# A change to a kernel

A Trainium2 kernel in raw Bass. Each change is traced through the code before it is run; then its result is given, and at the end why.

## The inputs

The reference program's inputs, by name, type and shape:

~~~text
x: float32 [12500, 64]
src: int32 [200000]
dst: int32 [200000]
edge_attr_64: float32 [200000, 64]
edge_weight1: float32 [200000, 1]
L0_gnn_We1: float32 [64, 64]
L0_gnn_be1: float32 [64]
L0_gnn_We2: float32 [64, 64]
L0_gnn_be2: float32 [64]
L0_gnn_Wn1: float32 [128, 128]
L0_gnn_bn1: float32 [128]
L0_gnn_Wn2: float32 [128, 64]
L0_gnn_bn2: float32 [64]
L0_gnn_Ws1: float32 [64, 64]
L0_gnn_bs1: float32 [64]
L0_gnn_Ws2: float32 [64, 64]
L0_gnn_bs2: float32 [64]
~~~

## The kernel

This version passes the check below. Parts that the changes do not touch are left out, as marked.

~~~python
from contextlib import ExitStack
import numpy as np
import concourse.bass as bass
from concourse import mybir
from concourse.alu_op_type import AluOpType as ALU
F32 = mybir.dt.float32
BF16 = mybir.dt.bfloat16
I32 = mybir.dt.int32
U8 = mybir.dt.uint8
ACT = mybir.ActivationFunctionType
AX_X = mybir.AxisListType.X
LN2 = float(np.log(2.0))
P = 128
PAIR = 2 * P
QUAD = 2 * PAIR
HALF = 64
W = 46
RING = 4
ARING = 16
EPS = 1e-5
SHARES = 2
SOON = 2
BRING = 8
ROWS0 = 32
ROWS_EVERY = 16
ROWS_N = 23
ROWS_BEFORE = 22
ROWS_TURN = (16,) * 8
ROWS_FIRST = tuple(sum(ROWS_TURN[:n]) for n in range(len(ROWS_TURN)))
IN_RANGE = "windows' places are the least of N - W and of destinations, which are nodes"
IN_X = "sources are nodes"
def reached(i, n):
    return not isinstance(i, int) or i >= n
def steps(eng, first, last, peel, unroll, body, tail=0):
    start = first + peel
    assert start % unroll == 0
    stop = start + max(0, (last - tail - start) // unroll * unroll)
    for i in range(first, min(start, last)):
        body(i, i % unroll)
    if stop > start:
        with eng.Fori(start, stop - unroll + 1, unroll) as base:
            for u in range(unroll):
                body(base + u, u)
    for i in range(stop, last):
        body(i, i % unroll)
def per_ring(i, u, ring, count):
    if isinstance(i, int):
        return count * (i // ring + 1)
    return (i - u + ring) * (count // ring)
def gnn_layer(nc, x, src, dst, edge_attr, dist, We1, be1, We2, be2, Wn1, bn1, Wn2, bn2,
              Ws1, bs1, Ws2, bs2, out):
    N, D = x.shape
    E = src.shape[0]
    F = 2 * D
    assert D == 64 and F == P and N > P
    PB = 125
    GN = 4 * PB
    NG = N // GN
    NB = 4 * NG
    assert NG * GN == N
    X_GROUPS = [0, 2, 8, 14, 20, NG]
    NS = len(X_GROUPS) - 1
    SB = -(-N // P)
    SB += SB % 2
    NQ = -(-E // QUAD)
    FULL = E // QUAD
    REM = E - FULL * QUAD
    REMP = REM - PAIR
    assert FULL == NQ - 1 and REMP > 0 and PAIR % REMP == 0 and REMP % 64 == 0
    NT = 4 * NQ
    RG = -(-NQ // P)
    RL = NQ - (RG - 1) * P
    assert RG > 1 and RL > 1
    ROW_QUADS = [ROWS0 + ROWS_EVERY * i for i in range(ROWS_N)]
    assert sum(ROWS_TURN) == P and all(n % 4 == 0 for n in ROWS_TURN) and 2 * len(ROWS_TURN) == ROWS_EVERY
    assert ROWS0 % 2 == 0 and ROWS0 >= ROWS_EVERY and ROW_QUADS[-1] < NQ - 4
    STEPS = 8
    NODE0 = 206
    BACK = 4
    EARLY = NG - 3
    TAIL0 = NODE0 + STEPS * EARLY
    assert NODE0 % 2 == 0 and EARLY % 2 == 0 and TAIL0 + STEPS < NQ < TAIL0 + STEPS + 3
    SHARE0 = 4
    SHARE1 = SHARE0 + 4 * (NG - SHARES)
    LATE = 16
    assert SHARES == 2 and SHARE0 % 4 == 0 and SHARE1 % ARING == 0 and SHARE1 < NODE0
    def group_at(s):
        return EARLY + (s - TAIL0) // STEPS, (s - TAIL0) % STEPS
    def rows_of(g):
        return P if g < RG - 1 else RL
    with ExitStack() as ctx:
        ctx.enter_context(nc.allow_non_contiguous_dma(reason="small tables"))
        def sb(name, shape, dt=F32):
            return ctx.enter_context(nc.sbuf_tensor(name, shape, dt))
        def sem(name):
            return ctx.enter_context(nc.semaphore(name))
        rel_tab = nc.dram_tensor("rel_tab", (2, RG * P, PAIR), U8, kind="Internal").ap()
        b_tab = nc.dram_tensor("b_tab", (N, F), F32, kind="Internal").ap()
        w_tab = nc.dram_tensor("w_tab", (1, RG * P * 2), I32, kind="Internal").ap()
        wb_tab = nc.dram_tensor("wb_tab", (1, RG * P * 2), I32, kind="Internal").ap()
# ... lines 101 to 119 left out
        epsb = sb("epsb", [P, 1])
        be1c = sb("be1c", [P, 1])
        bn1c = sb("bn1c", [P, 1])
        bs1c = sb("bs1c", [P, 1])
        neg_b = sb("neg_b", [P, 2])
# ... lines 125 to 160 left out
        lg = sb("lg", [P, 2, QUAD + PAIR])
# ... lines 162 to 167 left out
        dst_i = rows_d[:, :, :].rearrange("p g e -> p (g e)")[:, 0:NT].bitcast(I32)
        row_at = rows_i[0:1, :, :, :].rearrange("p a g e -> p (a g e)")[:, 0:ROWS_N * P]
        gen_flat = sb("gen_flat", [P, 10 * P])
        gen_oh = gen_flat[:, 0:8 * P].rearrange("p (k t w) -> p k t w", k=2, w=P)
# ... lines 172 to 178 left out
        ps = ctx.enter_context(nc.psum_tensor("ps", [P, 8, 512], F32))
        ps_xe, ps_s = ps[:, 4, :], ps[:, 7, :]
        ps_hg = [ps[:, 6, :], ps[:, 5, :]]
        ps_t = [ps[:, 4, 0:2 * PB], ps[:, 5, 0:2 * PB]]
        ps_sh = [ps[0:PB, 0:2, 0:2 * F], ps[0:PB, 2:4, 0:2 * F]]
# ... lines 184 to 190 left out
        ps_s_end = ps[:, 4, :]
        ld_src = [sem(f"ld_src{k}") for k in range(2)]
        ld_x = [sem(f"ld_x{k}") for k in range(NS)]
        ld_soon = sem("ld_soon")
        ld_dst, ld_dist, ld_wn, ld_w, ld_bd, ld_b = (sem(n) for n in (
            "ld_dst", "ld_dist", "ld_wn", "ld_w", "ld_bd", "ld_b"))
        zeroed, rows_filled, consts, iotas, iota_f, dve_chain = (sem(n) for n in (
            "zeroed", "rows_filled", "consts", "iotas", "iota_f", "dve_chain"))
        src_rows, rel_rows, row_t, row_e = (sem(n) for n in ("src_rows", "rel_rows", "row_t", "row_e"))
        rel_ready, rel_stored, rel_begun, w_ready, w_stored, w_loaded = (sem(n) for n in (
            "rel_ready", "rel_stored", "rel_begun", "w_ready", "w_stored", "w_loaded"))
        span_ready, span_t, flag_ready = sem("span_ready"), sem("span_t"), sem("flag_ready")
        acc_zeroed, shifted, bias_mm, bias_ready = (sem(n) for n in ("acc_zeroed", "shifted", "bias_mm", "bias_ready"))
        t_mm, t_e, sh_mm, sh_act, sh_dve = (sem(n) for n in ("t_mm", "t_e", "sh_mm", "sh_act", "sh_dve"))
        sh_st = [sem(f"sh_st{k}") for k in range(SHARES)]
        xg_b, lt_mm, lt_e, ls_mm, ls_b = (sem(n) for n in ("xg_b", "lt_mm", "lt_e", "ls_mm", "ls_b"))
        s_ea = {k: sem(f"s_ea{k}") for k in range(0, RING, 2)}
        s_ga = [sem(f"s_ga{k}") for k in range(ARING)]
        s_bw = {k: sem(f"s_bw{k}") for k in range(0, BRING, 2)}
        s_rel = {k: sem(f"s_rel{k}") for k in range(0, RING, 2)}
        xe_t, xe_e, oht_b, oh_b, z_mm, n_abs, e_abs, n_exp, e_exp, z_ln, hid_b, hg_mm, gc_b, msg_b, sc_mm, flushed = (
            sem(n) for n in ("xe_t", "xe_e", "oht_b", "oh_b", "z_mm", "n_abs", "e_abs", "n_exp", "e_exp", "z_ln", "hid_b",
                             "hg_mm", "gc_b", "msg_b", "sc_mm", "flushed"))
        g_wbc, g_dst, g_idx, g_begun, g_a, g_rel, g_src = (sem(n) for n in (
            "g_wbc", "g_dst", "g_idx", "g_begun", "g_a", "g_rel", "g_src"))
        g_oh, g_mm, g_add = ([sem(f"{n}{k}") for k in range(2)] for n in ("g_oh", "g_mm", "g_add"))
        ld_row, row_ready, wb_ready, wb_stored = (sem(n) for n in ("ld_row", "row_ready", "wb_ready", "wb_stored"))
        handed = sem("handed")
        s_stage = [sem(f"s_stage{k}") for k in range(2)]
        filled, hg_set = sem("filled"), sem("hg_set")
        x_sum, x_two, xc_ready = sem("x_sum"), sem("x_two"), sem("xc_ready")
        h_mm, h_abs, h_relu, h_exp, h_ln, h_b, y_mm, y_add, y_sq, y_sum, y_out, s_out = (sem(n) for n in (
            "h_mm", "h_abs", "h_relu", "h_exp", "h_ln", "h_b", "y_mm", "y_add", "y_sq", "y_sum", "y_out", "s_out"))
        v_eps, v_ln, r_exp, r_sq, r_cor, r_ready = (sem(n) for n in ("v_eps", "v_ln", "r_exp", "r_sq", "r_cor", "r_ready"))
        block = ctx.enter_context(nc.Block())
        def row(v):
            return v.rearrange("(a f) -> a f", a=1)
        def col(v):
            return v.rearrange("(f a) -> f a", a=1)
        def general_of(eng):
            eng.wait_ge(flag_ready, 1)
            return eng.value_load(flag_i[0:1, 0:1], min_val=0, max_val=1)
        def issue_ea(eng, q, u):
            if isinstance(q, int) and q == NQ - 1:
                full = edge_attr[q * QUAD:q * QUAD + PAIR, :].rearrange("(p j) d -> p (j d)", j=2)
                eng.dma_start(ea[:, u, 0, :], full).then_inc(s_ea[u], 16)
                part = edge_attr[q * QUAD + PAIR:E, :].rearrange("(p j) d -> p (j d)", j=2)
                eng.dma_start(ea[0:REMP // 2, u, 1, :], part).then_inc(s_ea[u], 16)
            else:
                two = edge_attr[bass.ds(q * QUAD, 2 * QUAD), :]
                eng.dma_start(ea[:, u:u + 2, :, :].rearrange("p q k c -> p (q k) c"),
                              two.rearrange("(m p j) d -> p m (j d)", p=P, j=2)).then_inc(s_ea[u], 16)
        N_DST = 4
        XCOLS = 3 * RG
        @block.sync
        def _(sp):
            def load_tail(t, to, done):
                sp.dma_start(to[0:RL - 1, RG - 1, :],
                             t[(RG - 1) * P * QUAD:FULL * QUAD].rearrange("(r e) -> r e", e=QUAD)).then_inc(done, 16)
                sp.dma_start(to[RL - 1:RL, RG - 1, 0:PAIR],
                             t[FULL * QUAD:FULL * QUAD + PAIR].rearrange("(r e) -> r e", r=1)).then_inc(done, 16)
                sp.dma_start(to[RL - 1:RL, RG - 1, PAIR:QUAD].rearrange("r (k e) -> r k e", e=REMP),
                             t[FULL * QUAD + PAIR:E].rearrange("(r e) -> r e", r=1).unsqueeze(1).broadcast_to(
                                 [1, PAIR // REMP, REMP])).then_inc(done, 16)
            def head(t, g0, g1):
                return t[g0 * P * QUAD:g1 * P * QUAD].rearrange("(g p e) -> p g e", p=P, e=QUAD)
            ed = dist.rearrange("e a -> (e a)")
            sp.dma_start(srcT[:, 0:4 * SOON].rearrange("p (m j) -> p m j", j=2),
                         src[0:SOON * QUAD].rearrange("(m p j) -> p m j", p=P, j=2)).then_inc(ld_soon, 16)
            sp.dma_start(rows_i[:, 0, 0:1, :], head(src, 0, 1)).then_inc(ld_src[0], 16)
            sp.dma_start(rows_i[:, 1, 0:RG - 1, :], head(dst, 0, RG - 1)).then_inc(ld_dst, 16)
            sp.wait_ge(rows_filled, 1)
            load_tail(dst, rows_i[:, 1], ld_dst)
            def load_ea(q, u):
                if reached(q, RING):
                    sp.wait_ge(xe_t, q - (RING - 2))
                issue_ea(sp, q, u)
            def load_rel(q, u):
                if reached(q, RING):
                    sp.wait_ge(oht_b, q - (RING - 2))
                    sp.sem_inc(rel_begun, 1)
                sp.dma_start(relb[:, u:u + 2, :].rearrange("p q e -> p (q e)"),
                             rel_tab[:, bass.ds(q, 2), :].rearrange("k q e -> k (q e)").unsqueeze(1).broadcast_to(
                                 [2, HALF, 2 * PAIR])).then_inc(s_rel[u], 16)
            def load_bw(q, v, firsts):
                if reached(q, BRING):
                    sp.wait_ge(z_mm, q - (BRING - 2))
                for n, first in enumerate(firsts):
                    sp.dma_start(bw[n % 2 * HALF:n % 2 * HALF + W, v + n // 2, :].bitcast(U8),
                                 b_bytes[bass.ds(first, W * F * 4)].rearrange("(r b) -> r b", b=F * 4)).then_inc(s_bw[v], 16)
            def load_rows(q):
                i, turn = divmod(q - (ROWS0 - ROWS_BEFORE), ROWS_EVERY)
                turn //= 2
                if not (q >= ROWS0 - ROWS_BEFORE and i < ROWS_N):
                    return
                if i == 0 and turn == 0:
                    sp.wait_ge(row_ready, 1)
                if i >= 2 and turn == 0:
                    sp.wait_ge(xe_t, ROW_QUADS[i - 2] + 1)
                first, n = ROWS_FIRST[turn], ROWS_TURN[turn]
                _, places = nc.values_load_multi_w_load_instructions(
                    row_at[:, i * P + first:i * P + first + n], engines=(mybir.EngineType.SP,), min_val=0,
                    max_val=(N - 1) * D * 4, skip_runtime_bounds_check_because=IN_X)
                for r, place in enumerate(places):
                    sp.dma_start(stage[first + r:first + r + 1, i % 2, :].bitcast(U8),
                                 x_bytes[bass.ds(place, D * 4)].rearrange("(r b) -> r b", r=1)).then_inc(s_stage[i % 2], 16)
            def hand_rows(q):
                i = (q - (ROWS0 - 4)) // ROWS_EVERY
                if (q - (ROWS0 - 4)) % ROWS_EVERY or not 0 <= i < ROWS_N:
                    return
                quad = ROW_QUADS[i]
                sp.wait_ge(s_stage[i % 2], P * 16 * (i // 2 + 1))
                sp.wait_ge(xe_t, quad - (ARING - 1))
                sp.dma_start(ga[:, quad % ARING, 1, 1, :], stage[:, i % 2, :]).then_inc(handed, 16)
            def load_x(n):
                some = slice(X_GROUPS[n], X_GROUPS[n + 1])
                sp.dma_start(xs[0:PB, :, :].rearrange("p (g b) d -> p g (b d)", b=4)[:, some, :],
                             x.rearrange("(g p b) d -> p g (b d)", p=PB, b=4)[:, some, :]).then_inc(ld_x[n], 16)
# ... lines 309 to 315 left out
            def store_share(g, slot):
                if isinstance(g, int) and g < SHARES:
                    sp.wait_ge(sh_act, g + 1)
                    sp.wait_ge(sh_dve, g + 1)
                else:
                    sp.wait_ge(ls_b, (g - SHARES) * 4 + 4)
                sp.dma_start(b_tab[bass.ds(g * GN, GN), :].rearrange("(p b) f -> p (b f)", b=4),
                             share[0:PB, slot, :, :].rearrange("p b f -> p (b f)")).then_inc(sh_st[slot], 16)
            def share_stored(half, slot):
                sp.wait_ge(sh_st[slot], half * 16 + 16)
# ... lines 326 to 331 left out
            def fast_step(q, v):
                if v % 2:
                    return
                u = v % RING
                n = 1 if isinstance(q, int) and q == NQ - 1 else 2
                _, firsts = nc.values_load_multi_w_load_instructions(
                    wb_all[0:1, bass.ds(q * 2, 2 * n)], engines=(mybir.EngineType.SP,), min_val=0, max_val=(N - W) * F * 4,
                    skip_runtime_bounds_check_because=IN_RANGE)
                load_rel(q, u)
                load_bw(q, v, firsts)
                load_rows(q)
                hand_rows(q)
            def general_step(q, u):
                if reached(q, 1):
                    sp.wait_ge(g_a, q * 128)
                sp.wait_ge(g_dst, 3)
                sp.wait_ge(ld_soon, 16)
                sp.dma_start(gen_idx[:, 0:4], srcT[:, bass.ds(q * 4, 4)]).then_inc(g_idx, 16)
                sp.dma_start(gen_idx[:, 4:8], dst_i[:, bass.ds(q * 4, 4)]).then_inc(g_idx, 16)
                if u % 2 == 0 and reached(q, RING):
                    load_ea(q, u)
            def store(g):
                sp.wait_ge(y_out, g + 1)
                rows = out[bass.ds(g * GN, GN), :].rearrange("(p b) d -> p (b d)", b=4)
                sp.dma_start(rows, xs[0:PB, bass.ds(g * 4, 4), :].rearrange("p b d -> p (b d)")).then_inc(s_out, 16)
            general = general_of(sp)
            with sp.If(general):
                sp.wait_ge(g_src, 1)
                sp.dma_start(w_bc, w_tab[:, 0:NQ * 2].broadcast_to([P, NQ * 2])).then_inc(g_wbc, 16)
                for n in range(1, NS):
                    load_x(n)
                steps(sp, 0, NQ, RING, RING, general_step, tail=1)
                with sp.Fori(0, EARLY) as g:
                    store(g)
            with sp.Else():
                sp.wait_ge(row_e, XCOLS)
                sp.dma_start(row_at.rearrange("p (i e) -> p i e", e=P),
                             src[(ROWS0 + 1 - ROWS_EVERY) * QUAD:(ROW_QUADS[-1] + 1) * QUAD].rearrange(
                                 "(a i e) -> a i e", a=1, e=ROWS_EVERY * QUAD)[:, :, (ROWS_EVERY - 1) * QUAD + PAIR + 1:ROWS_EVERY * QUAD:2]).then_inc(ld_row, 16)
                for q in range(BRING):
                    fast_step(q, q)
                for n in range(1, NS):
                    load_x(n)
                ahead = NODE0 + STEPS
                for q in range(BRING, NQ):
                    stored, made, node = (q - 12) // 4, (q - 7) // 4, (q - (ahead + STEPS - 1)) // STEPS
                    if q % 4 == 0 and 1 <= stored < NG:
                        share_stored(stored // 2, stored % 2)
                    fast_step(q, q % BRING)
                    if q % 4 == 3 and SHARES <= made < NG:
                        store_share(made, made % 2)
# ... lines 383 to 388 left out
        def _(pool):
            pool.memset(ident[:, :], 0.0).then_inc(consts, 1)
            pool.wait_ge(consts, 1)
            pool.affine_select(out=ident[:, :], in_=ident[:, :], compare_op=ALU.not_equal, fill=1.0,
                               base=0, pattern=[[-1, P]], channel_multiplier=1).then_inc(consts, 1)
            pool.iota(iota_i[:, :], pattern=[[1, P]], base=0, channel_multiplier=0).then_inc(iotas, 1)
            pool.iota(iota_pi[:, :], pattern=[[1, 1]], base=0, channel_multiplier=1).then_inc(iotas, 1)
            def gather(to, idx, t, done, inc=16):
                pool.indirect_dma_start(to[:, t % 2, t // 2, :], None, x,
                                        bass.IndirectOffsetOnAxis(ap=idx[:, t:t + 1], axis=0)).then_inc(done, inc)
            def gather_rows(to, idx, done):
                for t in range(4):
                    gather(to, idx, t, done)
            def fast_step(q):
                if q == 0:
                    pool.wait_ge(ld_soon, 16)
                if q == SOON:
                    pool.wait_ge(row_e, 1)
                if q >= P and q % P == 0:
                    pool.wait_ge(row_e, 2 * RG + q // P + 1)
                if q >= ARING:
                    pool.wait_ge(xe_t, q - (ARING - 1))
                to, idx, done = ga[:, q % ARING], srcT[:, 4 * q:4 * q + 4], s_ga[q % ARING]
                if q in ROW_QUADS:
                    gather(to, idx, 0, done)
                    gather(to, idx, 1, done)
                    pool.wait_ge(handed, 16 * (ROW_QUADS.index(q) + 1))
                    gather(to, idx, 2, done, 32)
                else:
                    gather_rows(to, idx, done)
            def general_step(q, u):
                pool.wait_ge(g_idx, q * 32 + 32)
                if reached(q, 1):
                    pool.wait_ge(xe_t, q)
                pool.sem_inc(g_begun, 1)
                gather_rows(ga[:, 0], gen_idx[:, 0:4], g_a)
                gather_rows(ga[:, 1], gen_idx[:, 4:8], g_a)
            for q in range(ARING):
                fast_step(q)
            general = general_of(pool)
            with pool.If(general):
                for q in range(ARING):
                    pool.wait_ge(s_ga[q], 64)
                pool.wait_ge(g_src, 1)
                steps(pool, 0, NQ, RING, RING, general_step, tail=1)
            with pool.Else():
                for q in range(ARING, NQ):
                    fast_step(q)
        @block.tensor
        def _(pe):
            pe.wait_ge(consts, 2)
            def transpose_rows(k, g, n):
                rows = rows_of(g)
                if n >= 2:
                    pe.wait_ge(row_e, n - 1)
                for t in range(4):
                    first = (t // 2) * PAIR + t % 2
                    mm = pe.transpose(ps[:, 6 + n % 2, t * P:t * P + rows],
                                      rows_f[k][0:rows, g, first:first + PAIR - 1:2], ident[0:rows, 0:rows])
                mm.then_inc(row_t, 1)
            def turn(g):
                pe.wait_ge(ld_x[0], 16)
                for h in range(2):
                    mm = pe.transpose(ps_t[g % 2][:, h * PB:(h + 1) * PB],
                                      xs[0:PB, 4 * g + 2 * h:4 * g + 2 * h + 2, :].rearrange("p c d -> p (c d)"),
                                      ident[0:PB, 0:PB])
                mm.then_inc(t_mm, 1)
            def shares(g):
                pe.wait_ge(t_e, g + 1)
                for h in range(2):
                    for c in range(2):
                        half = slice(c * D, (c + 1) * D)
                        mm = pe.matmul(ps_sh[g % 2][:, c, h * F:(h + 1) * F], xT[half, g % 2, h, :], wn1[half, 1, :],
                                       start=True, stop=True)
                mm.then_inc(sh_mm, 1)
# ... lines 464 to 486 left out
            pe.wait_ge(shifted, 1)
            pe.matmul(ps[:, 7, 0:D], shift[:, 0, :], wn2[:, :], start=True, stop=True)
            pe.matmul(ps[:, 7, D:2 * D], shift[0:D, 1, :], we2s[:, :], start=True, stop=True)
            pe.matmul(ps[:, 7, 2 * D:3 * D], shift[0:D, 2, :], ws2[0:D, :], start=True, stop=True).then_inc(bias_mm, 1)
            pe.wait_ge(bias_ready, 1)
            pe.wait_ge(ld_bd, 16 * 4)
            for hg in ps_hg:
                mm = pe.matmul(hg, ident[:, :], bsum[:, :, :, :].rearrange("p h k d -> p (h k d)"), start=True, stop=True)
            mm.then_inc(hg_set, 1)
            pe.wait_ge(sh_act, SHARES)
            pe.wait_ge(sh_dve, SHARES)
            def transposes(q, v):
                u = v % RING
                pe.wait_ge(s_ea[u - u % 2], per_ring(q, u, RING, 16) + (16 if isinstance(q, int) and q == NQ - 1 else 0))
                pe.wait_ge(s_ga[v], per_ring(q, v, ARING, 64))
                if reached(q, 1):
                    pe.wait_ge(xe_e, q)
                for k in range(2):
                    pe.transpose(ps_xe[:, k * P:(k + 1) * P], ea[:, u, k, :], ident[:, :])
                for j in range(2):
                    mm = pe.transpose(ps_xe[:, PAIR + j * P:PAIR + (j + 1) * P],
                                      ga[:, v, j, :, :].rearrange("p k d -> p (k d)"), ident[:, :])
                mm.then_inc(xe_t, 1)
            def gates_in(u, slot):
                for j in range(2):
                    half = slice(j * D, (j + 1) * D)
                    for k in range(2):
                        mm = pe.matmul(ps[k * D:(k + 1) * D, 2 * (u % 2) + j, PAIR:PAIR + P], we1[half, :],
                                       xe[half, slot, 0, k * P:(k + 1) * P], start=True, stop=True)
                return mm
            def share_turn(s):
                pe.wait_ge(xg_b, s)
                for h in range(2):
                    mm = pe.transpose(ps_lt[:, h, :], xg[0:PB, 2 * h:2 * h + 2, :].rearrange("p c d -> p (c d)"),
                                      ident[0:PB, 0:PB])
                mm.then_inc(lt_mm, 4)
            def share_half(s, h):
                pe.wait_ge(lt_e, s - (2 * h + 1))
                for c in range(2):
                    half = slice(c * D, (c + 1) * D)
                    mm = pe.matmul(ps_lsh[:, c, :], xT[half, 0, h, :], wn1[half, 1, :], start=True, stop=True,
                                   skip_group_check=True)
                mm.then_inc(ls_mm, 2)
            def share_step(s, off):
                if off == 0:
                    share_turn(s)
                if off % 2 == 1:
                    share_half(s, off // 2)
            def front(q, v, node=None, share_off=None):
                u, b = v % RING, v % BRING
                pe.wait_ge(xe_e, q + 1)
                if reached(q, 2):
                    pe.wait_ge(hid_b, q - 1)
                pe.wait_ge(oht_b, q + 1)
                pe.wait_ge(s_bw[b - b % 2], per_ring(q, b, BRING, 64) - (32 if isinstance(q, int) and q == NQ - 1 else 0))
                for end in range(2):
                    for k in range(2):
# ... lines 544 to 550 left out
                if share_off is not None:
                    share_step(q, share_off)
                gates_in(u, u).then_inc(z_mm, 1)
            def mid(q, u, hg):
                pe.wait_ge(hid_b, q + 1)
                pe.wait_ge(filled, q + 1)
                for t in range(4):
                    pe.matmul(hg[:, t * D:(t + 1) * D], hid[:, u % 2, t * P:(t + 1) * P], wn2[:, :],
                              start=False, stop=False, skip_group_check=True)
                gates = hg[:, PAIR:2 * PAIR].rearrange("p (k j d) -> p k j d", k=2, j=2)
                for j in range(2):
                    mm = pe.matmul(gates[:, :, j, :], hid[:, u % 2, QUAD + j * P:QUAD + (j + 1) * P],
                                   we2[:, :].rearrange("p (k d) -> p k d", k=2),
                                   start=False, stop=(j == 1), skip_group_check=True)
                mm.then_inc(hg_mm, 1)
            def back(q, u, sums=ps_s):
                pe.wait_ge(oh_b, q + 1 if isinstance(q, int) and q == NQ - 1 else q + 2)
                pe.wait_ge(msg_b, q + 1)
                if reached(q, 1) and sums is ps_s:
                    pe.wait_ge(flushed, q)
                for j in range(2):
                    for k in range(2):
                        mm = pe.matmul(sums[k * D:(k + 1) * D, 0:W], msg[:, u % 2, 2 * k + j, :],
                                       oh[:, u, 2 * k + j, :], start=(j == 0), stop=(j == 1))
                mm.then_inc(sc_mm, 1)
            def node_hidden(g, hidden_units=ps_h):
                sums = acc[:, bass.ds(g * GN, GN)].rearrange("f (p b) -> f b p", b=4)
                for h in range(2):
                    for c in range(2):
                        mm = pe.matmul(hidden_units[:, c, :], ws1d[:, h, :, :].rearrange("f i d -> f (i d)"), sums[:, 2 * h + c, :],
                                       start=(h == 0), stop=(h == 1), skip_group_check=True)
                mm.then_inc(h_mm, 1)
            def node_out(g, y=ps_y):
                pe.wait_ge(h_b, g + 1)
                if reached(g, 1):
                    pe.wait_ge(y_add, g)
                for c in range(2):
                    mm = pe.matmul(y[:, c, :], hidn[:, c * PB:(c + 1) * PB],
                                   ws2d[:, :, :].rearrange("f h d -> f (h d)"), start=True, stop=True)
                mm.then_inc(y_mm, 1)
            def node_step(s, g, off):
                if off == 0:
                    pe.wait_ge(flushed, s - BACK)
                    node_hidden(g)
                if off == 3:
                    node_out(g)
# ... lines 597 to 610 left out
            def general_step(q, u):
                pe.wait_ge(s_ea[u - u % 2], per_ring(q, u, RING, 16) + (16 if isinstance(q, int) and q == NQ - 1 else 0))
                pe.wait_ge(g_a, q * 128 + 128)
                if reached(q, 1):
                    pe.wait_ge(xe_e, q)
                for k in range(2):
                    pe.transpose(ps_xe[:, k * P:(k + 1) * P], ea[:, u, k, :], ident[:, :])
                for end in range(2):
                    for j in range(2):
                        mm = pe.transpose(ps[:, 4 + end, PAIR + j * P:PAIR + (j + 1) * P],
                                          ga[:, end, j, :, :].rearrange("p k d -> p (k d)"), ident[:, :])
                mm.then_inc(xe_t, 1)
                pe.wait_ge(xe_e, q + 1)
                if reached(q, 2):
                    pe.wait_ge(hid_b, q - 1)
                for end in range(2):
                    for k in range(2):
                        half = slice(k * D, (k + 1) * D)
                        pe.matmul(ps[:, 2 * (u % 2) + k, 0:PAIR], wn1[half, end, :], xe[half, end, 1, :],
                                  start=(end == 0), stop=(end == 1), skip_group_check=True)
                gates_in(u, 0).then_inc(z_mm, 1)
                mid(q, u, ps_hg[0])
                with pe.Fori(0, SB // 2) as b:
                    for k in range(2):
                        pe.wait_ge(msg_b, q + 1)
                        pe.wait_ge(g_oh[k], q * (SB // 2) + b + 1)
                        pe.wait_ge(g_add[1 - k], q * (SB // 2) + b + 1)
# ... lines 638 to 642 left out
            with pe.If(general):
                steps(pe, 0, NQ, RING, RING, general_step, tail=1)
                pe.wait_ge(flushed, NQ)
                with pe.Fori(0, NG) as g:
                    node_hidden(g)
                    node_out(g)
            with pe.Else():
# ... lines 650 to 666 left out
                back(NQ - 3, (NQ - 3) % RING)
                pe.wait_ge(flushed, NQ - 1 - BACK)
                node_hidden(NG - 2, ps_h_end)
                mid(NQ - 1, (NQ - 1) % RING, ps_hg[(NQ - 1) % 2])
                back(NQ - 2, (NQ - 2) % RING)
                node_out(NG - 2, ps_y_end)
                back(NQ - 1, (NQ - 1) % RING, ps_s_end)
                pe.wait_ge(flushed, NQ)
                pe.wait_ge(h_relu, NG - 1)
                node_hidden(NG - 1, ps_h_end)
                node_out(NG - 1, ps_y_end)
        @block.scalar
        def _(act):
            act.preload_act_table_set("sigmoid_and_others")
            def evacuate_rows(to, g, n):
                act.wait_ge(row_t, n + 1)
                rows = rows_of(g)
                tv = to[:, 4 * P * g:4 * (P * g + rows)].rearrange("p (r t) -> p t r", t=4)
                pv = ps[:, 6 + n % 2, :].rearrange("p (t r) -> p t r", t=4)[:, :, 0:rows]
                return tv, pv
# ... lines 687 to 697 left out
            act.dma_start(we2s[:, :], We2).then_inc(ld_w, 16)
            act.dma_start(bn1c[:, :], col(bn1)).then_inc(ld_w, 16)
            for h in range(2):
                half = slice(h * D, (h + 1) * D)
                act.dma_start(be1c[half, :], col(be1)).then_inc(ld_w, 16)
                act.dma_start(bs1c[half, :], col(bs1)).then_inc(ld_w, 16)
                act.dma_start(ws1[half, :], Ws1).then_inc(ld_w, 16)
# ... lines 705 to 712 left out
            for h in range(2):
                ins = act.activation(iota_p[h * HALF:(h + 1) * HALF, :], iota_pi[h * HALF:(h + 1) * HALF, :], ACT.Copy,
                                     bias=float(-HALF * h))
            ins.then_inc(iota_f, 1)
            act.wait_ge(w_ready, 1)
# ... lines 718 to 738 left out
            for r in range(RG):
                tv, pv = evacuate_rows(cutT, r, RG + 1 + r)
                act.activation(tv, pv, ACT.Sigmoid, bias=cutb[:, 0:1], scale=-5.0).then_inc(row_e, 1)
            act.preload_act_table_set("natural_log_exp_and_others")
            for r in range(1, RG):
                tv, pv = evacuate_rows(srcT, r, 2 * RG + r)
                act.copy(tv, pv).then_inc(row_e, 1)
            act.wait_ge(ld_w, 16 * 10)
            act.wait_ge(hg_set, 1)
            def evacuate(q, u):
                act.wait_ge(xe_t, q + 1)
                if reached(q, RING):
                    act.wait_ge(z_mm, q - (RING - 1))
                act.copy(xe[:, u, :, :].rearrange("p h e -> p (h e)"), ps_xe[:, :]).then_inc(xe_e, 1)
            def sizes(q, u):
                act.wait_ge(z_mm, q + 1)
                if reached(q, 2):
                    act.wait_ge(hid_b, q - 1)
                z = ps[:, 2 * (u % 2):2 * (u % 2) + 2, :]
                act.activation(lg[:, u % 2, 0:QUAD].rearrange("p (k e) -> p k e", k=2), z[:, :, 0:PAIR],
                               ACT.Abs, bias=bn1c[:, 0:1]).then_inc(n_abs, 1)
                act.activation(lg[:, u % 2, QUAD:QUAD + PAIR].rearrange("p (j e) -> p j e", j=2), z[:, :, PAIR:PAIR + P],
                               ACT.Abs, bias=be1c[:, 0:1]).then_inc(e_abs, 1)
            def logs(q, u):
                ln_n, ln_e = lg[:, u % 2, 0:QUAD], lg[:, u % 2, QUAD:QUAD + PAIR]
                act.wait_ge(n_abs, q + 1)
                act.activation(ln_n, ln_n, ACT.Exp, scale=-1.0).then_inc(n_exp, 1)
                act.wait_ge(e_abs, q + 1)
                act.activation(ln_e, ln_e, ACT.Exp, scale=-1.0).then_inc(e_exp, 1)
                act.wait_ge(n_exp, q + 1)
                act.activation(ln_n, ln_n, ACT.Ln, bias=1.0)
                act.wait_ge(e_exp, q + 1)
                act.activation(ln_e, ln_e, ACT.Ln, bias=1.0).then_inc(z_ln, 1)
            def fill(q, hg, ring):
                if reached(q, ring):
                    act.wait_ge(msg_b, q - (ring - 1))
                act.copy(hg, bsum[:, :, :, :].rearrange("p h k d -> p (h k d)")).then_inc(filled, 1)
            def share_rows(s):
                act.copy(xg[0:PB, :, :], xs[0:PB, bass.ds(s + 2 - SHARE0 + 4 * SHARES, 4), :]).then_inc(xg_b, 4)
            def share_turned(s):
                act.wait_ge(lt_mm, s)
                act.copy(xT[:, 0, :, :], ps_lt).then_inc(lt_e, 4)
            def load_ea(q, u):
                act.wait_ge(xe_t, q - (RING - 2))
                issue_ea(act, q, u)
            def fast_step(q, u, node=None, share_off=None):
                if isinstance(q, int) and q == 0:
                    evacuate(0, 0)
                    evacuate(1, 1)
                    load_ea(RING, 0)
                sizes(q, u)
                if share_off == 0:
                    share_turned(q)
                if node is not None and node[1] == 0:
                    node_sizes(node[0])
                if not isinstance(q, int) or q + 2 < NQ:
                    evacuate(q + 2, (u + 2) % RING)
                logs(q, u)
                fill(q, ps_hg[u % 2], 2)
                if u % 2 == 1:
                    load_ea(q + RING + 1, (u + 1) % RING)
                if share_off == 2:
                    share_rows(q)
                if node is not None:
                    node_step(*node)
            def general_step(q, u):
                act.wait_ge(xe_t, q + 1)
                act.copy(xe[:, 0, :, :].rearrange("p h e -> p (h e)"), ps_xe[:, :])
                act.copy(xe[:, 1, 1, :], ps[:, 5, PAIR:2 * PAIR]).then_inc(xe_e, 1)
                fill(q, ps_hg[0], 1)
                sizes(q, u)
                logs(q, u)
            def node_sizes(g, z=ps_h):
                act.wait_ge(h_mm, g + 1)
                act.activation(lgn[:, :].rearrange("p (c n) -> p c n", c=2), z, ACT.Abs, bias=bs1c[:, 0:1]).then_inc(h_abs, 1)
                act.activation(reln[:, :].rearrange("p (c n) -> p c n", c=2), z, ACT.Relu, bias=bs1c[:, 0:1]).then_inc(h_relu, 1)
            def node_log(g):
                act.wait_ge(h_abs, g + 1)
                act.activation(lgn[:, :], lgn[:, :], ACT.Exp, scale=-1.0).then_inc(h_exp, 1)
                act.wait_ge(h_exp, g + 1)
                act.activation(lgn[:, :], lgn[:, :], ACT.Ln, bias=1.0).then_inc(h_ln, 1)
            def node_square(g):
                act.wait_ge(y_add, g + 1)
                act.activation(sq[0:PB, :, :], xs[0:PB, bass.ds(g * 4, 4), :], ACT.Square).then_inc(y_sq, 1)
            def node_root(g):
                act.wait_ge(y_sum, g + 1)
                act.activation(lvar[0:PB, :], svar[0:PB, :], ACT.Ln, bias=epsb[0:PB, 0:1], scale=1.0 / D).then_inc(v_ln, 1)
                act.wait_ge(v_ln, g + 1)
                act.activation(rstd[0:PB, :], lvar[0:PB, :], ACT.Exp, scale=-0.5).then_inc(r_exp, 1)
            def node_step(g, off):
                if off == 0:
                    node_log(g)
                if off == 5:
                    node_square(g)
                if off == 6:
                    node_root(g)
# ... lines 835 to 842 left out
            with act.Else():
                for s in range(ARING):
                    if s == SHARE0 - 2:
                        act.wait_ge(ld_x[1], 16)
                    fast_step(s, s % RING, None, s % 4 if s >= 2 else None)
                for n in range(2, NS):
                    act.wait_ge(ld_x[n], 16)
                with act.Fori(ARING, SHARE1 - 7, 4) as s:
                    for u in range(4):
                        fast_step(s + u, u, None, u)
                for s in range(SHARE1 - 4, SHARE1):
                    fast_step(s, s % RING, None, 0 if s % 4 == 0 else None)
                steps(act, SHARE1, NODE0, 0, RING, fast_step)
                with act.Fori(0, EARLY) as g:
                    for u in range(STEPS):
                        fast_step(g * STEPS + (NODE0 + u), (NODE0 + u) % RING, (g, u))
                for q in range(TAIL0, NQ):
                    node = group_at(q) if q < NQ - 1 else None
                    sizes(q, q % RING)
                    if node is not None and node[1] == 0:
                        node_sizes(node[0])
                    if TAIL0 < q < NQ - 1:
                        evacuate(q + 1, (q + 1) % RING)
                    logs(q, q % RING)
                    fill(q, ps_hg[q % 2], 2)
                    if q % 2 == 1 and q + RING + 1 < NQ:
                        load_ea(q + RING + 1, (q + 1) % RING)
                    if node is not None:
                        node_step(*node)
                node_sizes(NG - 2, ps_h_end)
                node_log(NG - 2)
                node_square(NG - 2)
                node_sizes(NG - 1, ps_h_end)
                node_log(NG - 1)
                node_root(NG - 2)
                node_square(NG - 1)
                node_root(NG - 1)
        @block.vector
        def _(dve):
            chain = [0]
            def link(ins):
                chain[0] += 1
                ins.then_inc(dve_chain, 1)
                dve.wait_ge(dve_chain, chain[0])
# ... lines 887 to 971 left out
            def quad_cols(q):
                return bass.ds(q * 4, 4)
            def pick(q, u):
                dve.wait_ge(s_rel[u - u % 2], per_ring(q, u, RING, 16))
                if reached(q, 2):
                    dve.wait_ge(z_mm, q - 1)
                dve.tensor_scalar(ohT[:, u % 2, :], relb[:, u, :], iota_p[:, 0:1], None,
                                  ALU.is_equal).then_inc(oht_b, 1)
            def one_hot(q, u):
                if reached(q, 2):
                    dve.wait_ge(sc_mm, q - 1)
                dve.tensor_tensor(oh[:, u, :, :], ps_iota.unsqueeze(1).broadcast_to([P, 4, W]),
                                  relT[:, quad_cols(q)].unsqueeze(2).broadcast_to([P, 4, W]), ALU.is_equal).then_inc(oh_b, 1)
            def hidden(q, u):
                dve.wait_ge(z_ln, q + 1)
                if reached(q, 2):
                    dve.wait_ge(hg_mm, q - 1)
                dve.scalar_tensor_tensor(
                    out=hid[:, u % 2, 0:QUAD].rearrange("p (k e) -> p k e", k=2),
                    in0=ps[:, 2 * (u % 2):2 * (u % 2) + 2, 0:PAIR], scalar=neg_b[:, 0:1],
                    in1=lg[:, u % 2, 0:QUAD].rearrange("p (k e) -> p k e", k=2), op0=ALU.max, op1=ALU.add)
                dve.scalar_tensor_tensor(
                    out=hid[:, u % 2, QUAD:QUAD + PAIR].rearrange("p (j e) -> p j e", j=2),
                    in0=ps[:, 2 * (u % 2):2 * (u % 2) + 2, PAIR:PAIR + P], scalar=neg_b[:, 1:2],
                    in1=lg[:, u % 2, QUAD:QUAD + PAIR].rearrange("p (j e) -> p j e", j=2), op0=ALU.max, op1=ALU.add).then_inc(hid_b, 1)
            def message(q, u, hg, scattered=sc_mm):
                dve.wait_ge(hg_mm, q + 1)
                dve.tensor_tensor(gcut[:, u % 2, :].rearrange("p (t d) -> p t d", d=D),
                                  hg[:, PAIR:2 * PAIR].rearrange("p (t d) -> p t d", d=D),
                                  cutT[:, quad_cols(q)].unsqueeze(2).broadcast_to([P, 4, D]),
                                  ALU.mult).then_inc(gc_b, 1)
                dve.wait_ge(gc_b, q + 1)
                if scattered is not None:
                    if reached(q, 2):
                        dve.wait_ge(scattered, q - 1)
                dve.tensor_tensor(msg[:, u % 2, :, :].rearrange("p t d -> p (t d)"), hg[:, 0:PAIR],
                                  gcut[:, u % 2, :], ALU.mult).then_inc(msg_b, 1)
            places = [None] * (2 * RING)
            def load_places(q, n):
                _, places[0:2 * n] = nc.values_load_multi_w_load_instructions(
                    w_all[0:1, bass.ds(q * 2, 2 * n)], engines=(mybir.EngineType.DVE,), min_val=0, max_val=N - W,
                    skip_runtime_bounds_check_because=IN_RANGE)
            def flush(q, at, sums=ps_s):
                firsts = places[2 * at:2 * at + 2]
                dve.wait_ge(sc_mm, q + 1)
                if reached(q, 1):
                    dve.wait_ge(flushed, q)
                for k in range(2):
                    half = slice(k * D, (k + 1) * D)
                    ins = dve.tensor_tensor(acc[half, bass.ds(firsts[k], W)], acc[half, bass.ds(firsts[k], W)],
                                            sums[half, 0:W], ALU.add)
                ins.then_inc(flushed, 1)
            def share_half(s, g, half, slot, h):
                dve.wait_ge(ls_mm, s - SHARE0)
                if h == 0:
                    dve.wait_ge(sh_st[slot], half * 16)
                dve.tensor_copy(share[0:PB, slot, 2 * h:2 * h + 2, :], ps_lsh).then_inc(ls_b, 2)
            def fast_step(s, u, node=None, shares=None, at=None):
# ... lines 1030 to 1033 left out
                if shares is not None:
                    dve.wait_ge(z_ln, s)
                    share_half(s, *shares)
                if node is not None and node[1] == 4:
                    dve.wait_ge(z_ln, s)
                    node_add(node[0])
                if not known or 1 <= s <= NQ:
# ... lines 1041 to 1054 left out
            def center(k):
                dve.tensor_reduce(xmean[0:PB, bass.ds(k * 4, 4)], xs[0:PB, bass.ds(k * 4, 4), :], AX_X,
                                  ALU.add).then_inc(x_sum, 1)
                dve.wait_ge(x_sum, k + 1)
                dve.scalar_tensor_tensor(out=xs[0:PB, bass.ds(k * 4, 4), :], in0=xs[0:PB, bass.ds(k * 4, 4), :],
                                         scalar=2.0, in1=bs2r[0:PB, :].unsqueeze(1).broadcast_to([PB, 4, D]),
                                         op0=ALU.mult, op1=ALU.add).then_inc(x_two, 1)
                dve.wait_ge(x_two, k + 1)
                dve.scalar_tensor_tensor(
                    out=xs[0:PB, bass.ds(k * 4, 4), :],
                    in0=xmean[0:PB, bass.ds(k * 4, 4)].unsqueeze(2).broadcast_to([PB, 4, D]),
                    scalar=-2.0 / D, in1=xs[0:PB, bass.ds(k * 4, 4), :], op0=ALU.mult, op1=ALU.add).then_inc(xc_ready, 1)
            def general_step(q, u):
# ... lines 1068 to 1071 left out
                with dve.Fori(0, SB // 2) as b:
                    for k in range(2):
# ... lines 1074 to 1083 left out
                        dve.tensor_tensor(acc[0:D, cols], acc[0:D, cols], ps_s[0:D, 0:P],
                                          ALU.add).then_inc(g_add[k], 1)
                dve.memset(flagf[0:1, 1:2], 0.0).then_inc(flushed, 1)
            def node_hidden(g):
                dve.wait_ge(h_relu, g + 1)
                dve.wait_ge(h_ln, g + 1)
                dve.tensor_tensor(hidn[:, :], reln[:, :], lgn[:, :], ALU.add).then_inc(h_b, 1)
            def node_add(g, y=ps_y):
                dve.wait_ge(y_mm, g + 1)
                dve.wait_ge(xc_ready, g + 1)
                rows = xs[0:PB, bass.ds(g * 4, 4), :].rearrange("p (h c) d -> p c h d", c=2)
                dve.tensor_tensor(rows, y.rearrange("p c (h d) -> p c h d", h=2), rows, ALU.add).then_inc(y_add, 1)
            def node_sum(g):
                dve.wait_ge(y_sq, g + 1)
                dve.tensor_reduce(svar[0:PB, :], sq[0:PB, :, :], AX_X, ALU.add).then_inc(y_sum, 1)
                dve.wait_ge(y_sum, g + 1)
                dve.tensor_scalar(veps[0:PB, :], svar[0:PB, :], 1.0 / D, EPS, ALU.mult, ALU.add).then_inc(v_eps, 1)
            def node_scale(g):
                y, a, c = rstd[0:PB, :], rsq[0:PB, :], rcor[0:PB, :]
                dve.wait_ge(r_exp, g + 1)
                dve.scalar_tensor_tensor(out=a, in0=y, scalar=-0.5, in1=y, op0=ALU.mult, op1=ALU.mult).then_inc(r_sq, 1)
                dve.wait_ge(r_sq, g + 1)
                dve.wait_ge(v_eps, g + 1)
                dve.tensor_tensor(c, a, veps[0:PB, :], ALU.mult).then_inc(r_cor, 1)
                dve.wait_ge(r_cor, g + 1)
                dve.scalar_tensor_tensor(out=a, in0=c, scalar=1.5, in1=y, op0=ALU.add, op1=ALU.mult).then_inc(r_ready, 1)
                dve.wait_ge(r_ready, g + 1)
                rows = xs[0:PB, bass.ds(g * 4, 4), :]
                dve.tensor_tensor(rows, rows, a.unsqueeze(2).broadcast_to([PB, 4, D]), ALU.mult).then_inc(y_out, 1)
            def node_step(g, off):
                if off == 2:
                    node_hidden(g)
                if off == 6:
                    node_sum(g)
                if off == 7:
                    node_scale(g)
# ... lines 1120 to 1151 left out
                def four_steps(k, half, slot, last, this):
                    for u in range(RING):
                        shares = None
                        if u == 0 and last:
                            shares = (k, half - (1 - slot), 1 - slot, 1)
                        if u == 2 and this:
                            shares = (k + 1, half, slot, 0)
                        fast_step(k * RING + u, u, None, shares, None if isinstance(k, int) else u)
                    center(k - 1)
# ... lines 1161 to 1191 left out
_INS = ["x", "src", "dst", "edge_attr_64", "edge_weight1"] + [
    "L0_gnn_" + n for n in ("We1", "be1", "We2", "be2", "Wn1", "bn1", "Wn2", "bn2", "Ws1", "bs1", "Ws2", "bs2")]
def kernel(**inputs):
# ... lines 1195 to 1200 left out
    for name in _INS:
        a = _np.ascontiguousarray(inputs[name])
        arrays[f"in_{name}_dram"] = a
        args.append(nc.dram_tensor(f"in_{name}_dram", a.shape, _mybir.dt.from_np(a.dtype), kind="ExternalInput").ap())
    n, d = inputs["x"].shape
    out = nc.dram_tensor("out_0_dram", (n, d), _mybir.dt.float32, kind="ExternalOutput").ap()
# ... lines 1207 to 1210 left out
~~~

## The check

Each version is built for the chip and then run in the instruction-level simulator with its race detector on. The run must end, and the outputs must be finite and agree with the reference within bounds. A version can fail by a data race, a semaphore race, a deadlock, NaN or inf, wrong values, a read of memory that it has not written, or a refusal by the build. The simulator fills memory that was never written with NaN and refuses most reads of bytes that still belong to an earlier tile.

## Change 1, to the kernel above

~~~diff
--- before.py
+++ after.py
@@ -21,9 +21,9 @@
 SHARES = 2
 SOON = 2
 BRING = 8
-ROWS0 = 32
+ROWS0 = 80
 ROWS_EVERY = 16
-ROWS_N = 23
+ROWS_N = 20
 ROWS_BEFORE = 22
 ROWS_TURN = (16,) * 8
 ROWS_FIRST = tuple(sum(ROWS_TURN[:n]) for n in range(len(ROWS_TURN)))
@@ -73,7 +73,7 @@
     assert RG > 1 and RL > 1
     ROW_QUADS = [ROWS0 + ROWS_EVERY * i for i in range(ROWS_N)]
     assert sum(ROWS_TURN) == P and all(n % 4 == 0 for n in ROWS_TURN) and 2 * len(ROWS_TURN) == ROWS_EVERY
-    assert ROWS0 % 2 == 0 and ROWS0 >= ROWS_EVERY and ROW_QUADS[-1] < NQ - 4
+    assert ROWS0 % ARING == 0 and ROWS_EVERY == ARING and ROWS0 >= ROWS_EVERY and ROW_QUADS[-1] < NQ - 4
     STEPS = 8
     NODE0 = 206
     BACK = 4
@@ -208,8 +208,8 @@
         s_ga = [sem(f"s_ga{k}") for k in range(ARING)]
         s_bw = {k: sem(f"s_bw{k}") for k in range(0, BRING, 2)}
         s_rel = {k: sem(f"s_rel{k}") for k in range(0, RING, 2)}
-        xe_t, xe_e, oht_b, oh_b, z_mm, n_abs, e_abs, n_exp, e_exp, z_ln, hid_b, hg_mm, gc_b, msg_b, sc_mm, flushed = (
-            sem(n) for n in ("xe_t", "xe_e", "oht_b", "oh_b", "z_mm", "n_abs", "e_abs", "n_exp", "e_exp", "z_ln", "hid_b",
+        xe_t, xe_e, oht_b, oh_b, z_mm, z_abs, z_exp, z_ln, hid_b, hg_mm, gc_b, msg_b, sc_mm, flushed = (
+            sem(n) for n in ("xe_t", "xe_e", "oht_b", "oh_b", "z_mm", "z_abs", "z_exp", "z_ln", "hid_b",
                              "hg_mm", "gc_b", "msg_b", "sc_mm", "flushed"))
         g_wbc, g_dst, g_idx, g_begun, g_a, g_rel, g_src = (sem(n) for n in (
             "g_wbc", "g_dst", "g_idx", "g_begun", "g_a", "g_rel", "g_src"))
@@ -364,6 +364,7 @@
                 with sp.Fori(0, EARLY) as g:
                     store(g)
             with sp.Else():
+                sp.sem_inc(handed, ROWS0 - 2 * ARING)
                 sp.wait_ge(row_e, XCOLS)
                 sp.dma_start(row_at.rearrange("p (i e) -> p i e", e=P),
                              src[(ROWS0 + 1 - ROWS_EVERY) * QUAD:(ROW_QUADS[-1] + 1) * QUAD].rearrange(
@@ -412,7 +413,6 @@
                 if q in ROW_QUADS:
                     gather(to, idx, 0, done)
                     gather(to, idx, 1, done)
-                    pool.wait_ge(handed, 16 * (ROW_QUADS.index(q) + 1))
                     gather(to, idx, 2, done, 32)
                 else:
                     gather_rows(to, idx, done)
@@ -499,6 +499,8 @@
                 u = v % RING
                 pe.wait_ge(s_ea[u - u % 2], per_ring(q, u, RING, 16) + (16 if isinstance(q, int) and q == NQ - 1 else 0))
                 pe.wait_ge(s_ga[v], per_ring(q, v, ARING, 64))
+                if v == 0 and (not isinstance(q, int) or q in ROW_QUADS):
+                    pe.wait_ge(handed, q - ARING)
                 if reached(q, 1):
                     pe.wait_ge(xe_e, q)
                 for k in range(2):
@@ -756,19 +758,15 @@
                     act.wait_ge(hid_b, q - 1)
                 z = ps[:, 2 * (u % 2):2 * (u % 2) + 2, :]
                 act.activation(lg[:, u % 2, 0:QUAD].rearrange("p (k e) -> p k e", k=2), z[:, :, 0:PAIR],
-                               ACT.Abs, bias=bn1c[:, 0:1]).then_inc(n_abs, 1)
+                               ACT.Abs, bias=bn1c[:, 0:1])
                 act.activation(lg[:, u % 2, QUAD:QUAD + PAIR].rearrange("p (j e) -> p j e", j=2), z[:, :, PAIR:PAIR + P],
-                               ACT.Abs, bias=be1c[:, 0:1]).then_inc(e_abs, 1)
+                               ACT.Abs, bias=be1c[:, 0:1]).then_inc(z_abs, 1)
+            def exps(q, u):
+                act.wait_ge(z_abs, q + 1)
+                act.activation(lg[:, u % 2, :], lg[:, u % 2, :], ACT.Exp, scale=-1.0).then_inc(z_exp, 1)
             def logs(q, u):
-                ln_n, ln_e = lg[:, u % 2, 0:QUAD], lg[:, u % 2, QUAD:QUAD + PAIR]
-                act.wait_ge(n_abs, q + 1)
-                act.activation(ln_n, ln_n, ACT.Exp, scale=-1.0).then_inc(n_exp, 1)
-                act.wait_ge(e_abs, q + 1)
-                act.activation(ln_e, ln_e, ACT.Exp, scale=-1.0).then_inc(e_exp, 1)
-                act.wait_ge(n_exp, q + 1)
-                act.activation(ln_n, ln_n, ACT.Ln, bias=1.0)
-                act.wait_ge(e_exp, q + 1)
-                act.activation(ln_e, ln_e, ACT.Ln, bias=1.0).then_inc(z_ln, 1)
+                act.wait_ge(z_exp, q + 1)
+                act.activation(lg[:, u % 2, :], lg[:, u % 2, :], ACT.Ln, bias=1.0).then_inc(z_ln, 1)
             def fill(q, hg, ring):
                 if reached(q, ring):
                     act.wait_ge(msg_b, q - (ring - 1))
@@ -793,8 +791,9 @@
                     node_sizes(node[0])
                 if not isinstance(q, int) or q + 2 < NQ:
                     evacuate(q + 2, (u + 2) % RING)
+                exps(q, u)
+                fill(q, ps_hg[u % 2], 2)
                 logs(q, u)
-                fill(q, ps_hg[u % 2], 2)
                 if u % 2 == 1:
                     load_ea(q + RING + 1, (u + 1) % RING)
                 if share_off == 2:
@@ -807,6 +806,7 @@
                 act.copy(xe[:, 1, 1, :], ps[:, 5, PAIR:2 * PAIR]).then_inc(xe_e, 1)
                 fill(q, ps_hg[0], 1)
                 sizes(q, u)
+                exps(q, u)
                 logs(q, u)
             def node_sizes(g, z=ps_h):
                 act.wait_ge(h_mm, g + 1)
@@ -863,8 +863,9 @@
                         node_sizes(node[0])
                     if TAIL0 < q < NQ - 1:
                         evacuate(q + 1, (q + 1) % RING)
+                    exps(q, q % RING)
+                    fill(q, ps_hg[q % 2], 2)
                     logs(q, q % RING)
-                    fill(q, ps_hg[q % 2], 2)
                     if q % 2 == 1 and q + RING + 1 < NQ:
                         load_ea(q + RING + 1, (q + 1) % RING)
                     if node is not None:
~~~

### Trace

1. Diff, in order.
 - `ROWS0` 32→80, `ROWS_N` 23→20: `ROW_QUADS`, `row_at`, `stage` schedule.
 - Assert: `ROWS0 % ARING == 0`, `ROWS_EVERY == ARING`.
 - Semaphores `n_abs, e_abs, n_exp, e_exp` become `z_abs, z_exp`.
 - SP Else: `sp.sem_inc(handed, ROWS0 - 2 * ARING)`.
 - Pool: the wait on `handed` goes.
 - PE `transposes`: a wait on `handed` when `v == 0`.
 - ACT `sizes`, new `exps`, `logs`: increments moved, Exp and Ln merged over `lg[:, u%2, :]`.
 - ACT `fast_step` and tail: order exps, fill, logs; `general_step` gains exps.

2. Constants. `SHARE1 = 4 + 4*(NG-2)` is a multiple of 16, `NG-3` is even, and 384 < NQ-4. NG=25 fits: SHARE1=96, EARLY=22, TAIL0=382, NQ is 391 or 392. `ROW_QUADS` is 80, 96, ..., 384. The new assert gives 80 % 16 = 0 and 16 == 16. The end quad 384 is the same as before (32+16*22).

3. `row_at` load. The source slice is quads 65 to 384: 320*512 elements, so `(a i e)` with e=8192 gives i=20, equal to `ROWS_N`. Inside block i, offset 15*512+257 step 2 gives 128 elements from quad 65+16i+15 = 80+16i. These are the odd items of the second pair, t=3. Shapes agree, and the table shrinks.

4. SP schedule. `load_rows` starts at q=58. For i=0 the turns fall at q=58, 60, ..., 72, eight turns of 16 rows, 128 DMAs. `hand_rows` needs (q-76)%16==0, so q=76, an even step reached by `fast_step`; it waits for `s_stage[0]` at 2048 = 128*16. Last: i=19, turns 362..376, hand at 380, stage wait 2048*10. Every load set ends four steps before its hand.

5. Does `handed` count right? It starts with 48. Quad 80 waits 64 = 48+16; quad 96 waits 80 = 48+32; quad 384 waits 368 = 48+20*16. Exactly all increments so far are needed each time, so no partial DMA completion can satisfy a wait.

6. What about register-held q below 80? The condition `not isinstance(q, int)` makes them wait 16, 32, 48 for q=32, 48, 64. The initial 48 covers these, and SP issues it as its first Else instruction. Static q outside `ROW_QUADS` skips the wait. Above 384 the next multiple is 400, which would want 384 against a total of 368, a hang. But NQ is at most 392, so no such quad exists. `v` must equal q mod 16 because `s_ga[v]` and `per_ring(q, v, ARING, 64)` already use it that way.

7. Could the DMA of quad 80 increment while PE still waits for 48 at quad 64? `sp.wait_ge(xe_t, quad - 15)` is `xe_t` >= 65, reached only after quad 64's transposes, which follow that wait. DMA i+1 similarly needs `xe_t` >= quad_i+1, after PE has waited for DMA i. Two of these DMAs are never in flight together, which answers the Trainium skill's DMA page warning about two DMAs sharing a semaphore.

8. That page also says a DMA semaphore should be dedicated and be 0 at first DMA use, with waits at multiples of 16. Here it is 48 before the first DMA. The increment comes from the sequencer that later issues the DMAs, is itself a multiple of 16, and arithmetic stays exact. The printed lines show no builder check of it; this remains a small residue of risk.

9. The removed Pool wait. The neighbouring gathers write t=0 `[0,0]`, t=1 `[1,0]`, t=2 `[0,1]` of the slot; the hand-over writes `ga[:, slot, 1, 1, :]`, t=3. The bytes are disjoint. The reader was ordered through `s_ga` before; now PE waits for `s_ga[0]` (16+16+32=64 per round) and for `handed` itself. Is the overwrite side safe? The hand-over waits for quad-16's transposes, and so do the gathers (`xe_t`, q-15).

10. Stage reuse: `load_rows` at i>=2 waits `xe_t` >= `ROW_QUADS[i-2]+1`. That `xe_t` increment is on the transposes after the `handed` wait, so DMA i-2 has finished reading the stage. The chain holds through the new wait.

11. Can PE's new wait hang? Quad 80's hand-over is at SP step 76, whose `load_bw` wants `z_mm` >= 70, stage arrivals, and `xe_t` >= 65. ACT evacuates q+2, putting quad 80's transposes about two steps ahead of front(80); PE is then well past 70. None needs quad 80.

12. ACT `sizes`. The first Abs writes `lg` 0:512 with no increment, the second 512:768 with `z_abs`. The exps wait q+1 and read all 768. Does the second's completion cover the first? The PSUM page has ScalarE's queue strict FIFO and updates attached to engine instructions firing on completion. One engine's stream with both instructions before the increment gives this order. All 768 columns are written, so no NaN fill is read. Merged operands are contiguous, SBUF, fp32; bias 1.0 and scale -1.0 apply equally to both parts. Ln waits `z_exp` q+1, and `z_ln` now covers the one Ln over both parts.

13. Every printed `logs` call has an `exps` before it: `fast_step`, `general_step`, tail. Any use of the four removed names in unprinted lines cannot be seen; all printed uses are gone.

14. `fill` before `logs`: does a cycle appear? fill(q) waits `msg_b` >= q-1, i.e. message(q-2), and logs(q) now stands behind it. If DVE issued hidden(q), which wants `z_ln` q+1, before message(q-2), both would stop. The block of DVE `fast_step` is partly left out. The printed clues: share work in step s waits `z_ln` s, then `1 <= s <= NQ` opens a block that fits hidden(s-1). PE's tail runs back(NQ-3), mid(NQ-1), back(NQ-2), matching step s = front(s), back(s-3), mid(s-1). So message(q-2) fits DVE step q, behind hidden(q-1), wanting `z_ln` q, given by logs(q-1).

15. The PE side of that: at fill(q) ACT has passed `z_mm` q+1, so mid(q-2) and back(q-4) lie earlier in PE's stream under that order. message(q-2) wants `hg_mm` q-1 and `sc_mm` q-3. For q=0, 1 no msg wait is made; q=2 wants message(0), whose `z_ln` 1 is done. Node work in DVE step s wants ACT results of earlier steps (off 2 from 0, off 6 from 5, off 7 from 6), and shares want `lt_e` copied before exps. No cycle found.

16. PSUM: fill writes bank 6 or 5 after message(q-2) read it, which follows mid(q-2). mid(q) waits for both `hid_b` q+1 and `filled` q+1, so the earlier copy cannot meet it. The last fills, NQ-2 and NQ-1, only move ahead of their own logs. Where `ps_h` and `ps_y` sit is left out; ACT's reads of `ps_h` keep their places relative to fill.

17. Weighing: nothing printed breaks. The riskiest access is PE's read of the handed t=3 rows, closed by `pe.wait_ge(handed, q - ARING)` with counts exact from 64 to 368. Remaining risks are the DVE order in unprinted lines (a hang) and the semaphore that is not zero at its first DMA. The forecast is a pass.

Verdict before the run: it passes the check (chance of passing: 80 in 100).

### Result

The version passed the check.

## Why change 1 passed

A near version deadlocked:

~~~text
DeadlockException: Deadlock detected!
simulate(): machine quiescent with 5 timeline(s) still parked — deadlock:
  Core 0: PE waits for SP, SP waits for DVE, DVE waits for PE.
  The program has branches, so an instruction said to be still to come may never run.
  Core 0: PE is stuck at I-18886 (EventSemaphore, just before kernel.py:507): handed (Sem204) is 0 and must be >= 16. SP I-796 (EventSemaphore, just before kernel.py:292) would add 48, but comes 88 instructions after I-586, where SP is stuck; 20 more instructions would add to it.
[cut]
~~~

From that version to this one:

~~~diff
--- before.py
+++ after.py
@@ -286,5 +286,4 @@
                 if i == 0 and turn == 0:
                     sp.wait_ge(row_ready, 1)
-                    sp.sem_inc(handed, ROWS0 - 2 * ARING)
                 if i >= 2 and turn == 0:
                     sp.wait_ge(xe_t, ROW_QUADS[i - 2] + 1)
@@ -366,4 +365,5 @@
                     store(g)
             with sp.Else():
+                sp.sem_inc(handed, ROWS0 - 2 * ARING)
                 sp.wait_ge(row_e, XCOLS)
                 sp.dma_start(row_at.rearrange("p (i e) -> p i e", e=P),
~~~

The place most likely to break was PE's new `pe.wait_ge(handed, q - ARING)`. With a register-held q it also runs at quads that have no handed rows: 32, 48 and 64 ask for 16, 32 and 48. No DMA has raised `handed` by then, since the first hand-over is issued at SP step 76. `sp.sem_inc(handed, ROWS0 - 2 * ARING)` adds 80 - 32 = 48. It stands first in SP's Else branch, ahead of every wait of the step loop.

The near version had the same increment in `load_rows` under `i == 0 and turn == 0`, that is at step 58. Its message shows PE needing 16 with `handed` at 0, which is quad 32, and SP's +48 lying 88 instructions beyond SP's own wait for DVE. That wait is likely `sp.wait_ge(oht_b, q - (RING - 2))`; the message names only the engine. DVE's `pick` in turn waits for `z_mm` from PE, so SP could not get from the thirties to 58.

The rule comes from the code and the message: an increment must not sit behind waits that depend on what the waiter issues after its own wait. After that the counts are exact: 64 at quad 80, 368 at quad 384.

The trace in hindsight. The forecast was right. Step 6 decided it: the early register-held quads want 16 to 48, and the 48 is issued first in SP's Else; the near version's hang at 16 confirms that reasoning. Recounted: 20 blocks, loads at 58 to 72, hand at 76, last hand at 380, total 48 + 320 = 368. Step 11 lists SP's waits at 76 but omits `oht_b` >= 74 in `load_rel`; it needs `pick` of quad 73, so it does not depend on quad 80. Steps 14 and 15 rested on DVE order in left-out lines; the pass settles for the simulator that `fill` before `logs` makes no cycle. Step 16 left `ps_h` and `ps_y` unseen. NG = 25 in step 2 is inferred. Step 8's doubt about a DMA semaphore not at 0 stays open on a chip, not run.

To carry over. When a wait in a register-indexed loop also runs on trips that have no producer, compute the value asked on each such trip and check that the covering increment is issued before any wait of its own engine that depends on what the waiter issues after its own wait.
